# A change to a kernel

A Trainium2 kernel in raw Bass. Each change is traced through the code before it is run; then its result is given, and at the end why.

## The inputs

The reference program's inputs, by name, type and shape:

~~~text
x: float32 [6250, 256]
src: int32 [106250]
dst: int32 [106250]
edge_attr_256: float32 [106250, 256]
L0_gnn_W1: float32 [256, 512]
L0_gnn_b1: float32 [512]
L0_gnn_bn_gamma: float32 [512]
L0_gnn_bn_beta: float32 [512]
L0_gnn_W2: float32 [512, 256]
L0_gnn_b2: float32 [256]
L0_gnn_ln_w: float32 [256]
L0_gnn_ln_b: float32 [256]
L0_gnn_gn_w: float32 [256]
L0_gnn_gn_b: float32 [256]
L0_gnn_gn_ms: float32 [256]
L0_mix_W_qkv: float32 [256, 768]
L0_mix_b_qkv: float32 [768]
L0_mix_W_out: float32 [256, 256]
L0_mix_b_out: float32 [256]
L0_ffn_router_w: float32 [8, 256]
L0_ffn_w1: float32 [8, 682, 256]
L0_ffn_w2: float32 [8, 256, 682]
L0_ffn_w3: float32 [8, 682, 256]
~~~

## The kernel

This version passes the check below. Parts that the changes do not touch are left out, as marked.

~~~python
import math
from contextlib import ExitStack
import concourse.bass as bass
from concourse import mybir
F32 = mybir.dt.float32
F16 = mybir.dt.float16
I32 = mybir.dt.int32
ALU = mybir.AluOpType
ACT = mybir.ActivationFunctionType
AX = mybir.AxisListType
N = 6250
C = 256
E = 106250
CB = C // 128
TR = 125
NT = N // TR
HID = 2 * C
FB = HID // 128
# ... lines 19 to 22 left out
NB = -(-E // EB)
# ... lines 24 to 28 left out
HB = -(-H // 128)
HM = 128 * (HB - 1)
TAIL = H - HM
TAIL3 = 64
T3 = slice(TAIL3, TAIL3 + TAIL)
PAIRS = 2 * N
TAILS = 2 * CB * HM
W2S = TAILS + CB * 128
WL = W2S + HB * C
WP = WL // 2
PC = WL // 4
# ... lines 40 to 46 stand in the diff
LASTN = N - (PT - 1) * NP
MANY = 1024.0
ROW = C + 4
EPS = 1e-5
EPS_DIV = 1e-7
EPS_NORM = 1e-12
SX, SW, SG = 64.0, 256.0, 16.0
AHEAD = 3
SPLIT = TR // 16 * 16
MOVED = 32
def move_rows(eng, out, in_, sem):
# ... lines 58 to 76 left out
def build(nc, A, out):
    k = K()
    with ExitStack() as ctx:
        k.nc, k.A, k.out = nc, A, out
        k.sem = lambda name: ctx.enter_context(nc.semaphore(name))
        k.psum = [ctx.enter_context(nc.psum_tensor(f"bank{i}", [128, 512], F32)) for i in range(8)]
        def sb(name, shape, dt=F32, where=ctx):
            return where.enter_context(nc.sbuf_tensor(name, shape, dt))
        k.sb = sb
# ... lines 86 to 89 left out
        k.w_d = nc.dram_tensor("expert_weight_parts", (128, NX, 2, WL), F16, kind="Internal").ap()
        k.ident = sb("ident", [128, 128])
        k.ones = sb("ones", [128, 128])
        k.rwT = sb("router_wT", [128, CB, NX])
        k.consts = k.sem("consts_ready")
        k.eps = sb("eps", [128, 1])
        k.pool_turn = k.sem("pool_turn")
        k.CONST = 5
        k.LG = sb("logits", [TR, NT, NX])
        k.gsc = sb("norm_scale", [128, CB])
        k.gbi = sb("norm_bias", [128, CB])
# ... lines 101 to 108 stand in the diff
                    return early[-1]
                k.sem = early_sem
                tables(k, mid)
                with ExitStack() as st:
                    layernorm_stage(k, st)
                with ExitStack() as st:
                    edge_mix_stage(k, st)
                k.sem = lasting
                nc.clear_and_free_semaphores(early)
                nc.all_engine_barrier()
                with ExitStack() as st:
# ... lines 120 to 126 left out
def tables(k, st):
# ... lines 128 to 131 left out
    k.here = k.sb("in_first_tile", [128, NB], F32, st)
    k.next = k.sb("in_second_tile", [128, NB], F32, st)
    k.wk = k.sb("w_k", [128, CB, C], F32, st)
    k.wqv = k.sb("w_q_and_v_out", [128, CB, 2 * C], F32, st)
    k.wvo = k.sb("w_v_out", [128, CB, C], F32, st)
    k.bk = k.sb("b_k_rows", [128, C], F32, st)
    k.bvo = k.sb("b_v_out_rows", [128, C], F32, st)
    k.brow = k.sb("b_q_and_out_row", [1, 2 * C], F32, st)
    k.iota = k.sb("iota_window", [128, WIN], F32, st)
    k.GA = [k.sb(f"gathered{h}", [128, EK, C], F32, st) for h in range(2)]
# ... lines 142 to 147 stand in the diff
    for e in range(EK):
        pool.indirect_dma_start(out=rows[:, e, :], out_offset=None, in_=k.xn_d[:, :],
                                in_offset=bass.IndirectOffsetOnAxis(ap=k.src[:, b, e:e + 1], axis=0)).then_inc(done, 16)
def layernorm_stage(k, st):
    nc, sb, sem, A = k.nc, k.sb, k.sem, k.A
    G = 7
    NG = PT // G
    ON_ACT = 3
    NX_BUF = 3
    BANKS = 4
# ... lines 158 to 187 left out
    tab_in, w_in = sem("tables_in"), sem("weights_in")
# ... lines 189 to 192 left out
    bank = k.psum
    tile = lambda n, g: n * G + g
    valid = lambda n, g: rows_of(tile(n, g))
    with nc.Block() as block:
        @block.sync
        def _(sp):
            def load(n):
# ... lines 200 to 202 left out
                x, rows = X[n % NX_BUF], A["x"][n * G * NP:min(N, (n + 1) * G * NP), :]
                if n < NG - 1:
                    sp.dma_start(x[:, :, :], rows.rearrange("(g p) c -> p g c", g=G)).then_inc(x_in[n % NX_BUF], 16)
                else:
                    full = (G - 1) * NP
# ... lines 208 to 212 left out
            t = lambda name: A[name]
# ... lines 214 to 218 left out
            sp.dma_start(wqkv[:, :, :], t("L0_mix_W_qkv").rearrange("(b p) n -> p b n", p=128)).then_inc(w_in, 16)
            sp.dma_start(bq_row[:, :], t("L0_mix_b_qkv").partition_broadcast(128)).then_inc(w_in, 16)
            sp.dma_start(k.wout[:, :, :], t("L0_mix_W_out").rearrange("(b p) n -> p b n", p=128)).then_inc(w_in, 16)
            sp.dma_start(b_out_row[:, :], t("L0_mix_b_out").partition_broadcast(128)).then_inc(w_in, 16)
            sp.dma_start(rw[:, :], t("L0_ffn_router_w")).then_inc(w_in, 16)
            with nc.allow_non_contiguous_dma("one word of each channel"):
                sp.dma_start(bv_col[:, :], t("L0_mix_b_qkv")[2 * C:3 * C].rearrange("(b p) -> p b", p=128)).then_inc(w_in, 16)
# ... lines 226 to 228 left out
        def _(act):
            act.wait_ge(k.consts, k.CONST)
            for n in range(NG):
                h = n % 2
                act.wait_ge(var_done, n + 1)
                act.activation(std[h][:, :], mv[h][:, :, 1], ACT.Sqrt, bias=k.eps[:, :]).then_inc(std_done, 1)
                act.wait_ge(scale_done, n + 1)
                act.wait_ge(blank, 1)
                for g in range(G - ON_ACT, G):
                    v = valid(n, g)
                    last = act.activation(k.UTn[0:v, tile(n, g), :], X[n % NX_BUF][0:v, g, :], ACT.Identity,
                                          scale=rstd[h][0:v, g:g + 1], bias=nmr[h][0:v, g:g + 1])
                last.then_inc(xn_act, 1)
                for s, (g, w) in enumerate(STEPS):
                    m = n * NS + s
# ... lines 244 to 253 stand in the diff
            pool.memset(k.ident[:, :], 0.0)
            pool.memset(k.ones[:, :], 1.0).then_inc(k.consts, 1)
            pool.memset(k.eps[:, :], EPS).then_inc(k.consts, 1)
            pool.iota(k.iota[:, :], [[1, WIN]], base=0, channel_multiplier=0,
                      allow_small_or_imprecise_dtypes=True).then_inc(k.consts, 1)
            pool.iota(rank[:, :], [[0, 1]], base=0, channel_multiplier=1,
                      allow_small_or_imprecise_dtypes=True).then_inc(k.consts, 1)
            pool.memset(k.UTn[:, PT - 1:PT + 1, :], 0.0).then_inc(blank, 1)
            pool.drain()
            pool.affine_select(out=k.ident[:, :], in_=k.ident[:, :], compare_op=ALU.not_equal, fill=1.0,
                               base=0, pattern=[[-1, 128]], channel_multiplier=1).then_inc(k.consts, 1)
            def store(n):
                pool.wait_ge(xn_dve, n + 1)
                pool.wait_ge(xn_act, n + 1)
                rows, t = k.xn_d[n * G * NP:min(N, (n + 1) * G * NP), :], n * G
                if n < NG - 1:
                    pool.dma_start(rows.rearrange("(g p) c -> p g c", g=G), k.UTn[:, t:t + G, :]).then_inc(xn_st, 16)
                else:
                    full = (G - 1) * NP
# ... lines 273 to 277 left out
            pool.affine_select(out=k.dstl[:, NB - 1, :], in_=k.dstl[:, NB - 1, :], compare_op=ALU.is_ge, fill=0.5,
# ... lines 279 to 285 left out
        def _(dve):
# ... lines 287 to 312 left out
            def bases():
# ... lines 314 to 320 left out
                dve.tensor_scalar(k.btile[:, :], basei[0:1, 0, :], NP.bit_length() - 1, None, ALU.arith_shift_right)
                dve.tensor_scalar(basei[0:1, 1, :], basei[0:1, 0, :], NP - 1, None, ALU.bitwise_and)
# ... lines 323 to 328 left out
            def centred():
                dve.wait_ge(w_in, 16 * 6)
# ... lines 331 to 345 left out
            def locals_():
# ... lines 347 to 359 left out
                dve.tensor_scalar(wrapped[:, :, :], k.dstp[:, :, :], float(NP), float(-NP), ALU.is_ge, ALU.mult)
# ... lines 361 to 379 left out
            for n, work in enumerate((None, table_floats, bases, centred, turned_weights, locals_, products)):
# ... lines 381 to 384 left out
        def _(pe):
            pe.wait_ge(k.consts, k.CONST)
            def turn(n):
                pe.wait_ge(xn_dve, n + 1)
                pe.wait_ge(xn_act, n + 1)
                for s, (g, w) in enumerate(STEPS):
# ... lines 391 to 393 left out
                    for i in range(w):
                        v = valid(n, g + i)
                        for b in range(CB):
                            last = pe.transpose(bank[m % BANKS][:, i * C + b * NP:i * C + b * NP + v],
                                                k.UTn[0:v, tile(n, g + i), b * 128:(b + 1) * 128], k.ident[0:v, 0:v])
                    last.then_inc(tr_full, 1)
            def table_turns():
                for rows, at, done, count in ((dstf, 4, dst_turned, 1), (srcf, 6, src_turned, 2)):
                    pe.wait_ge(tab_f, count)
                    for e in range(EK):
                        last = pe.transpose(bank[at + e // 4][:, (e % 4) * NB:(e % 4 + 1) * NB],
                                            rows[:, :].rearrange("b (p k) -> b k p", k=EK)[:, e, :], k.ident[0:NB, 0:NB])
                    last.then_inc(done, 1)
            def base_rows():
# ... lines 408 to 411 left out
                pe.wait_ge(w_in, 16 * 6)
# ... lines 413 to 429 left out
            for n, work in enumerate((None, table_turns, base_rows, None, weight_products, None, None)):
# ... lines 431 to 433 left out
def edge_mix_stage(k, st):
    nc, sb, sem, A = k.nc, k.sb, k.sem, k.A
    two, three = range(2), range(3)
# ... lines 437 to 440 left out
    SEL = [sb(f"dst_select{h}", [128, EK, NP], F32, st) for h in three]
    XT = [sb(f"rows_in{h}", [128, C], F32, st) for h in two]
    KB = [sb(f"key{h}", [128, C], F32, st) for h in two]
# ... lines 444 to 446 left out
    VS = [sb(f"row_scaled{h}", [128, C + 1], F32, st) for h in two]
    K4 = [sb(f"key_fourth{h}", [128, C], F32, st) for h in two]
    Q2, Q4 = K2[0:2], K2[2]
    Q2T = [K4[h][:, :].rearrange("p (b n) -> p b n", b=CB) for h in two]
# ... lines 451 to 453 left out
    QD = [sb(f"query_scale{h}", [128, 1], F32, st) for h in two]
    RT = KB
    XS = [sb(f"node_rowsT{h}", [128, CB, NP], F32, st) for h in two]
    KX = sb("key_by_node", [128, CB, C + 1], F32, st)
    KXT = sb("key_by_nodeT", [128, CB, C], F32, st)
    nrow = sb("key_norm_row", [1, C], F32, st)
    knorm = sb("key_norms", [128, CB], F32, st)
    KW = sb("kv_out_weights", [128, CB, C], F32, st)
    WINP, KP, MP, NRM = k.psum[0:2], k.psum[2:4], k.psum[4:6], k.psum[6]
    QV, QTP, TP = k.psum[2:5], k.psum[5], k.psum[6:8]
# ... lines 464 to 470 stand in the diff
        "key_psum_full", "key_done", "key_squared_done", "row_scaled_done", "key_fourth_done", "key_rows_used"))
    kx_copied, kx_turned, kxt_copied, norm_std, kw_full, kw_ready = (sem(n) for n in (
        "key_by_node_copied", "key_by_node_turned", "key_by_nodeT_copied", "key_norm_std", "kv_out_full", "kv_out_ready"))
    qv_full, q2_done, q4_done, qn_done, qt_full, q2t_done, t_full, r_done = (sem(n) for n in (
        "query_value_full", "query_squared_done", "query_fourth_done", "query_norm_done", "queryT_full", "queryT_done",
        "mix_full", "residual_done"))
    xs_done = sem("node_rowsT_copied")
    stray_full, stray_out = sem("strays_summed"), sem("strays_copied")
    P1, P2 = 1, PT + 5
    FIN = PT + 3
# ... lines 481 to 483 left out
    ASK_BEGIN = -(-(P2 + 3) // SIX) * SIX
    ASK_END = (P2 + PT - 1) // SIX * SIX
# ... lines 486 to 488 left out
    def second_pass(b):
        t = b - P2
# ... lines 491 to 493 left out
    with nc.Block() as block:
        @block.sync
        def _(sp):
            def load(b):
# ... lines 498 to 500 left out
                sp.dma_start(EA[b % 3][:, :, :], A["edge_attr_256"][lo:lo + EB, :].rearrange("(p k) c -> p k c", k=EK)).then_inc(ea_in[b % 3], 16)
            def rows(t, again):
                v, n = rows_of(t), t + (PT if again else 0)
                if n >= 2:
                    if n - 2 < PT:
                        sp.wait_ge(rs_done, n - 1)
                    else:
                        sp.wait_ge(r_done, n - 2 - PT + 1)
                src = A["x"] if again else k.xn_d
                sp.dma_start(XT[n % 2][0:v, :], src[t * NP:t * NP + v, :]).then_inc(xt_in[n % 2], 16)
            def store(t):
# ... lines 512 to 517 stand in the diff
                if b + 2 < NB:
                    load(b + 2)
                if is_tile(b - P1):
                    rows(b - P1, False)
                if is_tile(b - P2):
# ... lines 523 to 532 stand in the diff
                if b >= AHEAD:
                    pool.wait_ge(added, b - AHEAD + 1)
                gather(k, pool, b, GA[b % AHEAD], g_in[b % AHEAD])
        @block.vector
        def _(dve):
            def select(b):
                if b > 1:
                    dve.wait_ge(win_full, b - 2)
                dve.tensor_tensor(SEL[b % 3][:, :, :], k.iota[:, :].unsqueeze(1).to_broadcast([128, EK, WIN]),
                                  k.dstp[:, b, :].unsqueeze(2).to_broadcast([128, EK, WIN]), ALU.is_equal)
            def add(b):
# ... lines 544 to 551 left out
            def into_tiles(b):
# ... lines 553 to 555 left out
                at = dve.value_load(k.btile[0:1, b:b + 1], min_val=0, max_val=PT - 1)
                for j, here in enumerate((k.here, k.next)):
                    u = k.UTn[:, bass.ds(at + j, 1), :].rearrange("p a c -> p (a c)")
# ... lines 559 to 599 left out
            def residual(t):
                v, h = rows_of(t), t % 2
                n = t + PT
                dve.wait_ge(q2_done, t + 1)
                if t >= 2:
                    dve.wait_ge(r_done, t - 1)
                dve.tensor_scalar(QD[h][0:v, :], QS[0:v, t:t + 1], EPS_DIV, EPS_NORM, ALU.add, ALU.mult)
                dve.drain()
                dve.wait_ge(qn_done, t + 1)
                dve.tensor_tensor(QD[h][0:v, :], QD[h][0:v, :], QN[0:v, t:t + 1], ALU.max)
                dve.drain()
                dve.reciprocal(QD[h][0:v, :], QD[h][0:v, :])
                dve.drain()
                dve.wait_ge(t_full, t + 1)
                dve.wait_ge(xt_in[n % 2], 16 * (n // 2 + 1))
                if t >= 2:
                    dve.wait_ge(r_out[h], 16 * (t // 2))
                dve.scalar_tensor_tensor(RT[h][0:v, :], TP[h][0:v, 0:C], QD[h][0:v, :], XT[n % 2][0:v, :], ALU.mult, ALU.add)
                dve.drain()
                dve.tensor_tensor(RT[h][0:v, :], RT[h][0:v, :], QV[t % 3][0:v, C:2 * C], ALU.add).then_inc(r_done, 1)
            select(0)
            for b in range(NB):
                add(b)
                if b >= LATER:
                    into_tiles(b - LATER)
                if is_tile(b - P2 - 2):
                    residual(b - P2 - 2)
                if is_tile(b - P1):
                    key(b - P1)
                if is_tile(b - P1 - 1):
# ... lines 630 to 639 stand in the diff
                act.wait_ge(added, b + 1)
                act.activation(EA[b % 3][:, :, :], EA[b % 3][:, :, :], ACT.Relu).then_inc(relu_done, 1)
            def squared(t):
                v = rows_of(t)
                act.wait_ge(kb_done, t + 1)
                if t >= 3:
                    act.wait_ge(kv_used, t - 2)
                act.activation(K2[t % 3][0:v, :], KB[t % 2][0:v, :], ACT.Square, accum_out=KS[t % 3][0:v, :]).then_inc(k2_done, 1)
            def fourth(t):
                v, h = rows_of(t), t % 2
# ... lines 650 to 661 left out
            def query_fourth(t):
                v, h = rows_of(t), t % 2
                act.wait_ge(q2_done, t + 1)
                if t >= 1:
                    act.wait_ge(q4_done, t)
                act.activation(Q4[0:v, :], Q2[h][0:v, :], ACT.Square, accum_out=QF[0:v, t:t + 1]).then_inc(q4_done, 1)
            def query_turned(t):
                v, h = rows_of(t), t % 2
                act.wait_ge(qt_full, t + 1)
                if t >= 2:
                    act.wait_ge(t_full, t - 1)
                act.activation(Q2T[h][:, :, 0:v], QTP[:, 0:C].rearrange("p (b n) -> p b n", b=CB)[:, :, 0:v], ACT.Copy).then_inc(q2t_done, 1)
            def query_norm(t):
                v = rows_of(t)
                act.wait_ge(q4_done, t + 1)
                act.activation(QN[0:v, t:t + 1], QF[0:v, t:t + 1], ACT.Sqrt).then_inc(qn_done, 1)
            def rowsT(n):
                if n >= 2:
                    if n - 2 < PT:
                        act.wait_ge(kp_full, n - 1)
# ... lines 682 to 690 stand in the diff
                    rowsT(b + 1 - P2 + PT)
                if is_tile(b - P2 - 1):
                    query_fourth(b - P2 - 1)
                    query_turned(b - P2 - 1)
                    query_norm(b - P2 - 1)
                if is_tile(b - P2):
                    query(b - P2)
                if is_tile(b - P1):
                    squared(b - P1)
                if is_tile(b - P1 - 1):
                    fourth(b - P1 - 1)
# ... lines 702 to 711 stand in the diff
            def scatter(b, j):
                if not first_two(b):
                    pe.wait_ge(evac, b - LATER + 1)
                pe.wait_ge(relu_done, b + 1)
                for e in range(EK):
                    last = pe.matmul(WINP[j % 2][:, 0:C], SEL[j % 3][:, e, :], EA[j % 3][:, e, :], start=e == 0, stop=e == EK - 1)
                last.then_inc(win_full, 1)
            def keys(t, j, v):
                h = j % 2
                pe.wait_ge(xs_done, t + 1)
                for c in range(CB):
                    last = pe.matmul(KP[h][0:v, 0:C], XS[h][:, c, 0:v], k.wk[:, c, :], start=c == 0, stop=c == CB - 1)
# ... lines 724 to 747 left out
            def query_value(t, j, v):
                if the_first(t):
                    pe.wait_ge(kw_ready, 1)
                if not (isinstance(t, int) and t < 3):
                    pe.wait_ge(r_done, t - 2)
                pe.wait_ge(xs_done, t + PT + 1)
                for c in range(CB):
                    pe.matmul(QV[j % 3][0:v, :], XS[(j + PT) % 2][:, c, 0:v], k.wqv[:, c, :], start=c == 0, stop=False)
                pe.matmul(QV[j % 3][0:v, :], k.ones[0:1, 0:v], k.brow[0:1, :], start=False, stop=True).then_inc(qv_full, 1)
            def query_turns(t, j, v):
                h = j % 2
                pe.wait_ge(q2_done, t + 1)
                for c in range(CB):
                    last = pe.transpose(QTP[:, c * NP:c * NP + v], Q2[h][0:v, c * 128:(c + 1) * 128], k.ident[0:v, 0:v])
                last.then_inc(qt_full, 1)
            def mixed(t, j, v):
                h = j % 2
                pe.wait_ge(q2t_done, t + 1)
                if the_first(t):
                    pe.wait_ge(stray_out, 1)
                for c in range(CB):
                    last = pe.matmul(TP[h][0:v, 0:C], Q2T[h][:, c, 0:v], KW[:, c, :], start=c == 0, stop=c == CB - 1)
                last.then_inc(t_full, 1)
            def turn(b):
                for t, work in ((b - P1, keys), (b - P1 - 2, key_sums), (b - P2, query_value), (b - P2 - 1, query_turns)):
                    if is_tile(t):
# ... lines 774 to 783 stand in the diff
                for j in range(SIX):
                    b = i * SIX + j
                    keys(b - P1, j - P1, NP)
                    key_sums(b - P1 - 2, j - P1 - 2, NP, False, False)
                    scatter(b, j)
            for b in range(KEY_END, ASK_BEGIN):
                turn(b)
            with pe.Fori(ASK_BEGIN // SIX, ASK_END // SIX) as i:
                for j in range(SIX):
                    b = i * SIX + j
                    query_value(b - P2, j - P2, NP)
                    query_turns(b - P2 - 1, j - P2 - 1, NP)
                    scatter(b, j)
                    mixed(b - P2 - 1, j - P2 - 1, NP)
            for b in range(ASK_END, NB):
                turn(b)
            for t in range(NB - P2 - 1, PT):
                query_turns(t, t, rows_of(t))
                mixed(t, t, rows_of(t))
def stray_stage(k, st):
    nc, sb, sem, A = k.nc, k.sb, k.sem, k.A
# ... lines 805 to 807 left out
    SEL = sb("stray_select", [128, EK, NP], F32, st)
# ... lines 809 to 820 left out
    with nc.Block() as block:
        @block.sync
        def _(sp):
            there_are = sp.value_load(k.strays[0:1, 0:1], min_val=0, max_val=E)
            with sp.If(there_are > 0):
                sp.dma_start(dsti[:, 0:NB - 1, :], A["dst"][0:(NB - 1) * EB].rearrange("(b p k) -> p b k", p=128, k=EK)).then_inc(dst_in, 16)
                sp.dma_start(dsti[:, NB - 1, :], A["dst"][LAST:E].rearrange("(p k) -> p k", k=EK)).then_inc(dst_in, 16)
                def load(b, lo):
                    sp.wait_ge(idx_ready, b + 1)
                    sp.dma_start(EA[:, :, :], A["edge_attr_256"][bass.ds(lo, EB), :].rearrange("(p k) c -> p k c", k=EK)).then_inc(ea_in, 16)
# ... lines 831 to 844 left out
        def _(dve):
            there_are = dve.value_load(k.strays[0:1, 0:1], min_val=0, max_val=E)
            with dve.If(there_are > 0):
# ... lines 848 to 859 left out
                def batch(b, lo):
# ... lines 861 to 868 left out
                    with dve.Fori(0, PT) as t:
                        for e in range(EK):
                            last = dve.tensor_scalar(SEL[:, e, :], k.iota[:, 0:NP], local[:, e:e + 1], None, ALU.is_equal)
                        last.then_inc(sel_done, 1)
                        dve.drain()
                        dve.tensor_scalar(local[:, :], local[:, :], float(NP), None, ALU.subtract)
# ... lines 875 to 882 left out
            with pe.If(there_are > 0):
                def batch(b, lo):
                    with pe.Fori(0, PT) as t:
                        pe.wait_ge(sel_done, b * PT + t + 1)
                        for e in range(EK):
                            last = pe.matmul(SUM[:, 0:C], SEL[:, e, :], MSG[:, e, :], start=e == 0, stop=e == EK - 1)
                        last.then_inc(sums_full, 1)
                batches(pe, batch)
def gnn_mlp_stage(k, st):
    nc, sb, sem, A = k.nc, k.sb, k.sem, k.A
# ... lines 893 to 902 stand in the diff
    ost = sb("out_stats", [128, CB, NC, 6], F32, st)
    hmv = sb("hidden_mv", [128, FB, 2], F32, st)
    omv = sb("out_mv", [128, CB, 2], F32, st)
# ... lines 906 to 913 stand in the diff
    ut_full, ut_done = sem("node_sumT_full"), sem("node_sumT_copied")
    UC = [sb(f"node_sumT{h}", [128, CB, UP], F32, st) for h in range(2)]
    TP = k.psum[6:8]
    gsum_in, gsum_out, empty, empty_out = sem("graph_sum_in"), sem("graph_sum_out"), sem("empty_row_ready"), sem("empty_rows_out")
    HP = [k.psum[0:2], k.psum[2:4]]
    OP = k.psum[4:6]
    GP = k.psum[6]
    NRAW = 3
    RAW = [sb(f"raw_weights{m}", [128, PC], F32, st) for m in range(NRAW)]
    PARTS = [sb(f"weight_parts{m}", [128, 2, PC], F16, st) for m in range(NRAW)]
    raw_in = [sem(f"raw_weights_in{m}") for m in range(NRAW)]
    parts_out = [sem(f"weight_parts_out{m}") for m in range(NRAW)]
    wt_hi, wt_lo = sem("weights_high"), sem("weights_low")
    TURNS = [*range(2, NU - 1), *range(NU + 2, NU + NC - 3)]
    def pieces_at(c):
        if c not in TURNS:
            return range(0)
        i = TURNS.index(c)
        return range(i * PIECES // len(TURNS), (i + 1) * PIECES // len(TURNS))
# ... lines 933 to 945 stand in the diff
                if n >= NRAW:
                    sp.wait_ge(wt_lo, n - NRAW + 1)
                at = n % 2 * PC
                sp.dma_start(RAW[n % NRAW][:, :], A["L0_ffn_w"][n // 2, :, at:at + PC]).then_inc(raw_in[n % NRAW], 16)
            def store(n):
# ... lines 951 to 956 stand in the diff
                store(n)
                if n + NRAW < PIECES:
                    load(n + NRAW)
            sp.wait_ge(empty_out, 16)
            for m in range(NRAW):
                sp.wait_ge(parts_out[m], 16 * len(range(m, PIECES, NRAW)))
        @block.gpsimd
        def _(pool):
# ... lines 965 to 971 stand in the diff
                for b in range(CB):
                    for j in range(-(-width(c) // NP)):
                        last = pe.transpose(TP[h][:, b * UP + j * NP:b * UP + (j + 1) * NP],
                                            k.UTn[:, 2 * c + j, b * 128:(b + 1) * 128], k.ident[:, :])
                last.then_inc(ut_full, 1)
            def up(c, h):
                w = width(c)
                pe.wait_ge(ut_done, c + 1)
                if c > 1:
                    pe.wait_ge(h_used, c - 1)
                for f in range(FB):
                    for b in range(CB):
                        last = pe.matmul(HP[h][f // 2][:, (f % 2) * UP:(f % 2) * UP + w], W1[:, b, f * 128:(f + 1) * 128],
                                         UC[h][:, b, 0:w], start=b == 0, stop=b == CB - 1)
                last.then_inc(h_full, 1)
            turn(0, 0)
# ... lines 988 to 994 stand in the diff
                for q in range(CB):
                    for f in range(FB):
                        last = pe.matmul(OP[h][:, q * CH:(q + 1) * CH], W2[:, f, q * 128:(q + 1) * 128], ACTV[h][:, f, :],
                                         start=f == 0, stop=f == FB - 1)
                last.then_inc(o_full, 1)
            pairs(pe, NC, down)
            for n, w in ((0, 2), (1, 2)):
                pe.wait_ge(gsum_in, n + 1)
                pe.matmul(GP[:, n * 2:n * 2 + w], k.ones[:, :], tmp[:, n, 0:w], start=True, stop=True).then_inc(gsum_out, 1)
        @block.scalar
        def _(act):
            act.wait_ge(col_in, 16 * 9)
            def weight_high(n):
# ... lines 1008 to 1011 left out
                act.activation(PARTS[m][:, 0, :], RAW[m][:, :], ACT.Copy, scale=SW).then_inc(wt_hi, 1)
            for c in range(NU):
                w = width(c)
                act.wait_ge(h_full, c + 1)
                for f in range(FB):
                    last = act.activation(HT[:, f, c * UP:c * UP + w], HP[c % 2][f // 2][:, (f % 2) * UP:(f % 2) * UP + w],
                                          ACT.Identity, bias=cols[:, 0, f:f + 1])
# ... lines 1019 to 1024 left out
            def activate(c, h):
# ... lines 1026 to 1029 left out
                for f in range(FB):
# ... lines 1031 to 1042 left out
        def _(dve):
# ... lines 1044 to 1048 left out
            def seen(c):
                dve.wait_ge(h_used, c + 1)
                for f in range(FB):
# ... lines 1052 to 1066 left out
            for f in range(FB):
# ... lines 1068 to 1073 left out
            dve.wait_ge(col_in, 16 * 9)
            dve.tensor_tensor(sc[:, 0, :], sc[:, 0, :], cols[:, 1, :], ALU.mult)
# ... lines 1076 to 1078 left out
            dve.tensor_tensor(sc[:, 1, :], cols[:, 2, :], sc[:, 1, :], ALU.subtract).then_inc(sc_done, 1)
            dve.sem_inc(o_used, 2)
            def copy_out(c, h):
# ... lines 1082 to 1084 left out
                for q in range(CB):
                    last = dve.tensor_scalar(k.UT[:, q, c * CH:(c + 1) * CH], OP[h][:, q * CH:(q + 1) * CH],
                                             outs[:, 0, q:q + 1], None, ALU.add)
# ... lines 1088 to 1096 left out
            b2, ln_w, ln_b, gn_w, gn_b, gn_ms = (outs[:, i, :] for i in range(6))
# ... lines 1098 to 1155 left out
def residual_stage(k, st):
    nc, sb, sem = k.nc, k.sb, k.sem
    G = 5
    NG = NT // G
    two = range(2)
    DEEP, OUT = 4, 3
    Z = [sb(f"activatedT{h}", [128, G, CB, TR], F32, st) for h in two]
    R = [sb(f"residual_in{m}", [TR, G, C], F32, st) for m in range(DEEP)]
    XN = [sb(f"tokens{m}", [TR, G, C], F32, st) for m in range(OUT)]
    XT = [sb(f"tokensT{h}", [128, G, CB, TR], F32, st) for h in two]
# ... lines 1166 to 1177 left out
    with nc.Block() as block:
# ... lines 1179 to 1198 left out
        def _(act):
# ... lines 1200 to 1204 left out
            def logits(n):
                act.wait_ge(lg_full, n + 1)
                act.activation(k.LG[:, n * G:(n + 1) * G, :], LP[0:TR, 0:G * NX].rearrange("p (g e) -> p g e", g=G),
                               ACT.Copy).then_inc(lg_done, 1)
            activate(0)
            activate(1)
            for n in range(NG):
# ... lines 1212 to 1216 left out
                for g in range(G):
                    act.wait_ge(xt_full, n * G + g + 1)
                    act.activation(XT[n % 2][:, g, :, :], XP[g % 2][:, 0:CB * TR].rearrange("p (b n) -> p b n", b=CB),
                                   ACT.Copy).then_inc(xt_free, 1)
# ... lines 1221 to 1284 left out
def moe_stage(k, st):
    W = k.sb("expert_weights", [128, NX, 2, WL], F16, st)
    te = k.sb("tile_expert", [1, FT + 1], I32, st)
    tef = k.sb("tile_expert_rows", [128, FT + 1], F32, st)
# ... lines 1289 to 1293 left out
    for lo, hi in ((0, USUAL), (USUAL, FT)):
        with ExitStack() as low:
            expert_stage(k, low, W, te, tef, used, lo, hi)
def dispatch_stage(k, st, W, te, tef, used):
    nc, sb, sem, A = k.nc, k.sb, k.sem, k.A
    two = range(2)
    GP = 5
    NG = NT * 2 // GP
    LANE = [sb(f"slot_lane_select{h}", [TR, GP, 128], F32, st) for h in two]
    COL = [sb(f"slot_column_token{h}", [TR, GP, SLOTS], F32, st) for h in two]
# ... lines 1304 to 1307 left out
    run = [T(f"running{h}", [128, NT, NX]) for h in two]
    cnt = [T(f"expert_ends{h}", [128, NX]) for h in two]
    tiles, tilesi, base = T("expert_tiles", [128, NX]), T("expert_tiles_i", [128, NX], I32), T("expert_base", [128, NX])
    tri, iof, iot, back = T("earlier_partition", [TR, TR]), T("iota_tiles", [128, FT + 1]), T("tile_past", [128, FT + 1, NX]), T("back_rank", [TR, NX])
# ... lines 1312 to 1316 left out
    w_in = sem("expert_weights_in")
# ... lines 1318 to 1321 left out
    with nc.Block() as block:
        @block.sync
        def _(sp):
            for e in range(NX):
                sp.dma_start(W[:, e, :, :], k.w_d[:, e, :, :]).then_inc(w_in, 16)
            sp.wait_ge(w_in, 16 * NX)
        @block.gpsimd
        def _(pool):
            pool.memset(tri[:, :], 1.0)
            pool.iota(back[:, :], [[-1, NX]], base=NX, channel_multiplier=0, allow_small_or_imprecise_dtypes=True).then_inc(ready, 1)
            pool.iota(iof[:, :], [[1, FT + 1]], base=0, channel_multiplier=0, allow_small_or_imprecise_dtypes=True).then_inc(ready, 1)
# ... lines 1333 to 1338 left out
            pool.affine_select(out=tri[:, :], in_=tri[:, :], compare_op=ALU.is_gt, fill=0.0, base=0,
                               pattern=[[1, TR]], channel_multiplier=-1).then_inc(ready, 1)
        @block.scalar
        def _(act):
            act.wait_ge(shifted, 1)
            act.activation(prob[:, :, :], prob[:, :, :], ACT.Exp).then_inc(exped, 1)
            with nc.allow_non_contiguous_dma("four words of each token"):
# ... lines 1346 to 1361 left out
        def _(dve):
# ... lines 1363 to 1398 left out
            for i, m in enumerate((m1, m2)):
# ... lines 1400 to 1416 left out
            ts(tiles[:, :], acc[:, NT - 1, :], TT - 1.0, None, ALU.add)
# ... lines 1418 to 1420 left out
            ts(tilesi[:, :], tilesi[:, :], TT.bit_length() - 1, None, ALU.arith_shift_right)
# ... lines 1422 to 1436 left out
            ts(base[:, :], base[:, :], float(TT), None, ALU.mult)
# ... lines 1438 to 1443 left out
            for i, (o, w) in enumerate(((oh1, w1), (oh2, w2))):
# ... lines 1445 to 1464 left out
            tt(iot[:, :, :], iof[:, :].unsqueeze(2).to_broadcast([128, FT + 1, NX]),
               ends[:, :].unsqueeze(1).to_broadcast([128, FT + 1, NX]), ALU.is_ge)
# ... lines 1467 to 1481 left out
def expert_stage(k, st, W, te, tef, used, lo, hi):
    nc, NTILES = k.nc, hi - lo
    sb = lambda name, *a: k.sb(f"{name}_{lo}", *a)
    sem = lambda name: k.sem(f"{name}_{lo}")
    two = range(2)
    TB = TT // 128
    JB = 512 // TT
    SN = HB // JB
    XG = [sb(f"rows{h}", [128, TB, ROW], F32, st) for h in two]
    X16 = [sb(f"rowsT_parts{h}", [128, 2, CB, TT], F16, st) for h in two]
    SIL = [sb(f"silu{s}", [128, 512], F32, st) for s in two]
    GF = [sb(f"gated{s}", [128, 512], F32, st) for s in two]
    G16 = [sb(f"gated_parts{h}", [128, 2, HB * TT], F16, st) for h in two]
    YS = [sb(f"expert_out{h}", [128, TB, C], F32, st) for h in two]
    gate = sb("row_gates", [128, NTILES + 1, TB], F32, st)
    gd = sb("gate_terms", [128, 2, TB], F32, st)
    xg_in = [sem(f"rows_in{h}") for h in two]
# ... lines 1499 to 1503 left out
    def reached(eng):
        if lo == 0:
            return ExitStack()
        return eng.If(eng.value_load(used[0:1, 0:1], min_val=0, max_val=FT) > lo)
    def tiles(eng, body):
        body(0, 0, False, False)
        body(1, 1, False, True)
        if NTILES // 2 > 1:
            with eng.Fori(1, NTILES // 2) as i:
                for h in two:
# ... lines 1514 to 1518 left out
    def halves(s):
        if s < SN - 1:
            return [(slice(0, 128), slice(0, 512), False)]
        return [(slice(0, 128), slice(0, 512 - TT), False), (T3, slice(512 - TT, 512), True)]
    with nc.Block() as block:
# ... lines 1524 to 1528 left out
        def _(pool):
            with reached(pool):
                for h in two:
                    pool.memset(G16[h][:, :, (HB - 1) * TT:HB * TT], 0.0).then_inc(g_blank, 1)
                def gather(i):
                    pool.wait_ge(x_done, i + 1)
                    for t in range(TB):
                        at = (lo + i) * TB + t
                        pool.indirect_dma_start(out=XG[i % 2][:, t, :], out_offset=None, in_=k.tok_d[:, :],
                                                in_offset=bass.IndirectOffsetOnAxis(ap=k.row_of[:, at:at + 1], axis=0)).then_inc(xg_in[i % 2], 16)
                def add(i):
# ... lines 1540 to 1543 left out
                    for t in range(TB):
                        at = (lo + i) * TB + t
                        pool.indirect_dma_start(out=k.acc_d[:, :], out_offset=bass.IndirectOffsetOnAxis(ap=k.sum_of[:, at:at + 1], axis=0),
# ... lines 1547 to 1555 left out
        def _(pe):
            with reached(pe):
                def turn(i, h):
                    pe.wait_ge(xg_in[h], (i - h) * (8 * TB) + 16 * TB)
                    pe.wait_ge(x_done, i + 2)
                    for b in range(CB):
                        for t in range(TB):
                            last = pe.transpose(XP[:, b * TT + t * 128:b * TT + (t + 1) * 128], XG[h][:, t, b * 128:(b + 1) * 128], k.ident[:, :])
                    last.then_inc(xt_full, 1)
                def hidden(i, h, s, e):
# ... lines 1566 to 1569 left out
                    for m, bank in ((0, H1[r]), (1, H3[r])):
                        for jj in range(JB):
                            if s == SN - 1 and jj == JB - 1:
                                if m == 1:
                                    continue
                                at, step = TAILS, 128
                            else:
                                at, step = m * CB * HM + (JB * s + jj) * 128, HM
                            n = 0
                            for b in range(CB):
                                for wp, xp in ((0, 0), (0, 1), (1, 0)):
                                    last = pe.matmul(bank[:, jj * TT:(jj + 1) * TT], w(e, wp, at + b * step, 128),
# ... lines 1582 to 1584 left out
                def down(i, h, e):
                    pe.wait_ge(g_lo, (i + 1) * SN)
                    pe.wait_ge(y_done, i + 1)
                    for t in range(TB):
                        n = 0
                        for j in range(HB):
                            for gp, wp in ((0, 0), (0, 1), (1, 0))[0:3 if j < HB - 1 else 2]:
                                last = pe.matmul(YP[h][:, t * C:(t + 1) * C], G16[h][:, gp, j * TT + t * 128:j * TT + (t + 1) * 128],
# ... lines 1593 to 1597 left out
                def tile(i, h, _, before):
                    e = expert_of(i)
                    eb = expert_of(i - 1) if before else None
                    for s in range(SN):
                        hidden(i, h, s, e)
                        if s == 0:
                            turn(i + 1, 1 - h)
                    if before:
                        down(i - 1, 1 - h, eb)
# ... lines 1607 to 1609 left out
        def _(act):
            with reached(act):
                def rows_high(i, h):
                    act.wait_ge(xt_full, i + 1)
                    act.activation(X16[h][:, 0, :, :], XP[:, :].rearrange("p (b n) -> p b n", b=CB), ACT.Copy, scale=SX).then_inc(x_hi, 1)
                def step(i, h, s):
                    r = (SN * h + s) % 2
                    act.wait_ge(h_full, i * SN + s + 1)
                    for at, cols, tail in halves(s):
                        last = act.activation(SIL[r][at, cols], H1[r][0:TAIL if tail else 128, cols], ACT.Silu, scale=1.0 / (SX * SW))
                    last.then_inc(silu_done, 1)
                    act.wait_ge(g_done, i * SN + s + 3)
                    for at, cols, tail in halves(s):
                        last = act.activation(G16[h][at, 0, s * 512 + cols.start:s * 512 + cols.stop], GF[r][at, cols], ACT.Copy)
                    last.then_inc(g_hi, 1)
                def out(i, h):
# ... lines 1626 to 1628 left out
                    for t in range(TB):
                        act.activation(YS[h][:, t, :], YP[h][:, t * C:(t + 1) * C], ACT.Copy,
# ... lines 1631 to 1635 left out
                def tile(i, h, before2, before):
                    for s in range(SN):
                        step(i, h, s)
                        if s == 0:
                            rows_high(i + 1, 1 - h)
                            if before2:
                                out(i - 2, h)
# ... lines 1643 to 1646 left out
        def _(dve):
            with reached(dve):
# ... lines 1649 to 1652 left out
                def rows_low(i, h):
# ... lines 1654 to 1657 left out
                    word = lambda n: XG[h][:, :, C + n]
                    flat = lambda a: a[:, bass.ds(i, 1), :].rearrange("p a t -> p (a t)")
                    dve.tensor_tensor(gd[:, 0, :], word(0), word(1), ALU.subtract)
                    dve.tensor_scalar(gd[:, 1, :], word(2), tef[:, bass.ds(i + lo, 1)], None, ALU.is_equal)
# ... lines 1662 to 1664 left out
                    dve.tensor_tensor(flat(gate), gd[:, 0, :], word(1), ALU.add)
                    dve.drain()
                    dve.sem_inc(x_done, 1)
                def step(i, h, s):
                    r = (SN * h + s) % 2
                    dve.wait_ge(silu_done, i * SN + s + 1)
                    for at, cols, tail in halves(s):
                        last = dve.scalar_tensor_tensor(GF[r][at, cols], (H1 if tail else H3)[r][at, cols], SG / (SX * SW), SIL[r][at, cols],
# ... lines 1673 to 1675 left out
                    for at, cols, tail in halves(s):
                        to = slice(s * 512 + cols.start, s * 512 + cols.stop)
                        low = G16[h][0:TAIL, 0, to] if tail else G16[h][at, 1, to]
                        last = dve.tensor_tensor(low, GF[r][at, cols], G16[h][at, 0, to], ALU.subtract)
                    last.then_inc(g_lo, 1)
                rows_low(0, 0)
                def tile(i, h, before2, before):
                    for s in range(SN):
                        step(i, h, s)
                        if s == 0:
                            rows_low(i + 1, 1 - h)
                tiles(dve, tile)
_INS = ['x', 'src', 'dst', 'edge_attr_256', 'L0_gnn_W1', 'L0_gnn_b1', 'L0_gnn_bn_gamma', 'L0_gnn_bn_beta', 'L0_gnn_W2',
        'L0_gnn_b2', 'L0_gnn_ln_w', 'L0_gnn_ln_b', 'L0_gnn_gn_w', 'L0_gnn_gn_b', 'L0_gnn_gn_ms', 'L0_mix_W_qkv',
        'L0_mix_b_qkv', 'L0_mix_W_out', 'L0_mix_b_out', 'L0_ffn_router_w', 'L0_ffn_w']
def lay_weights(np, w1, w2, w3):
    a = np.zeros((NX, 128, WL), np.float32)
    for m, w in enumerate((w1, w3)):
        for b in range(CB):
            wT = np.asarray(w)[:, :, b * 128:(b + 1) * 128].transpose(0, 2, 1)
            at = (m * CB + b) * HM
            a[:, :, at:at + HM] = wT[:, :, 0:HM]
            at = TAILS + b * 128 + m * TAIL3
            a[:, :, at:at + TAIL] = wT[:, :, HM:H]
# ... lines 1700 to 1705 left out
def kernel(**inputs):
# ... lines 1707 to 1716 left out
    out = nc.dram_tensor("out", (N + TT, C), F32, kind="ExternalOutput").ap()
# ... lines 1718 to 1720 left out
~~~

## The check

Each version is built for the chip and then run in the instruction-level simulator with its race detector on. The run must end, and the outputs must be finite and agree with the reference within bounds. A version can fail by a data race, a semaphore race, a deadlock, NaN or inf, wrong values, a read of memory that it has not written, or a refusal by the build. The simulator fills memory that was never written with NaN and refuses most reads of bytes that still belong to an earlier tile.

## Change 1, to the kernel above

~~~diff
--- before.py
+++ after.py
@@ -40,7 +40,8 @@
 PIECES = NX * WL // PC
 TT = 256
 FT = (PAIRS + NX * (TT - 1)) // TT
-USUAL = FT - 2
+USUAL = FT - 3
+FIRST = 7
 SLOTS = (FT + 1) * TT // 128
 NP = 128
 PT = -(-N // NP)
@@ -101,8 +102,18 @@
         with ExitStack() as big:
             k.UTn = sb("node_sum", [128, PT + 1, C], F32, big)
             k.UT = k.UTn[:, :, :].rearrange("p t c -> p (t c)")[:, 0:CB * N].rearrange("p (b n) -> p b n", b=CB)
+            k.XNA = sb("xnT_first", [128, FIRST, CB, NP], F32, big)
+            k.w1_in, k.col_in = k.sem("gnn_w1_in"), k.sem("gnn_columns_in")
+            k.r_out = [k.sem(f"residual_out{h}") for h in range(2)]
+            words = k.XNA[:, :, :, :].rearrange("p t b n -> p (t b n)")
+            at = CB * HID
+            k.W1 = words[:, 0:at].rearrange("p (b n) -> p b n", b=CB)
+            k.fill = words[:, at:at + TT // 128 * C].rearrange("p (t c) -> p t c", c=C)
+            at += TT // 128 * C
+            k.cols = words[:, at:at + 3 * FB].rearrange("p (i b) -> p i b", b=FB)
+            k.outs = words[:, at + 3 * FB:at + 3 * FB + 6 * CB].rearrange("p (i b) -> p i b", b=CB)
             with ExitStack() as mid:
-                k.XNT = sb("xnT", [128, PT, CB, NP], F32, mid)
+                k.XNB = sb("xnT_rest", [128, PT - FIRST, CB, NP], F32, mid)
                 lasting, early = k.sem, []
                 def early_sem(name):
                     early.append(nc.alloc_semaphore(name=name))
@@ -142,6 +153,8 @@
     k.g_in = [k.sem(f"gathered_in{h}") for h in range(2)]
     k.strays = k.sb("stray_count", [1, 1], I32, st)
     k.stray_col = k.sb("stray_counts", [128, 1], F32, st)
+def turned_tiles(k, t, n):
+    return k.XNA[:, t:t + n, :, :] if t < FIRST else k.XNB[:, t - FIRST:t - FIRST + n, :, :]
 def rows_of(t):
     return min(NP, N - t * NP)
 def gather(k, pool, b, rows, done):
@@ -244,10 +257,10 @@
                     act.wait_ge(tr_full, m + 1)
                     v = valid(n, g)
                     if v == NP:
-                        act.activation(k.XNT[:, tile(n, g):tile(n, g) + w, :, :].rearrange("p t b n -> p (t b n)"),
+                        act.activation(turned_tiles(k, tile(n, g), w).rearrange("p t b n -> p (t b n)"),
                                        bank[m % BANKS][:, 0:w * C], ACT.Copy).then_inc(tr_free, 1)
                     else:
-                        act.activation(k.XNT[:, tile(n, g), :, 0:v],
+                        act.activation(turned_tiles(k, tile(n, g), 1)[:, 0, :, 0:v],
                                        bank[m % BANKS][:, 0:C].rearrange("p (b n) -> p b n", b=CB)[:, :, 0:v], ACT.Copy).then_inc(tr_free, 1)
         @block.gpsimd
         def _(pool):
@@ -464,7 +477,7 @@
     STRAY = k.psum[7]
     ea_in = [sem(f"edge_attr_in{h}") for h in three]
     xt_in = [sem(f"rows_in_{h}") for h in two]
-    r_out = [sem(f"residual_out{h}") for h in two]
+    r_out = k.r_out
     added, relu_done, win_full, evac = (sem(n) for n in (
         "edges_added", "relu_done", "window_full", "window_added"))
     kp_full, kb_done, k2_done, rs_done, k4_done, kv_used = (sem(n) for n in (
@@ -512,6 +525,14 @@
                 v = rows_of(t)
                 sp.wait_ge(r_done, t + 1)
                 sp.dma_start(k.r_d[t * NP:t * NP + v, :], RT[t % 2][0:v, :]).then_inc(r_out[t % 2], 16)
+            def mlp_weights():
+                sp.wait_ge(xs_done, PT + FIRST)
+                sp.dma_start(k.W1, A["L0_gnn_W1"].rearrange("(b p) n -> p b n", p=128)).then_inc(k.w1_in, 16)
+                with nc.allow_non_contiguous_dma("one word a partition"):
+                    for i, name in enumerate(("L0_gnn_b1", "L0_gnn_bn_gamma", "L0_gnn_bn_beta")):
+                        sp.dma_start(k.cols[:, i, :], A[name].rearrange("(b p) -> p b", p=128)).then_inc(k.col_in, 16)
+                    for i, name in enumerate(("L0_gnn_b2", "L0_gnn_ln_w", "L0_gnn_ln_b", "L0_gnn_gn_w", "L0_gnn_gn_b", "L0_gnn_gn_ms")):
+                        sp.dma_start(k.outs[:, i, :], A[name].rearrange("(b p) -> p b", p=128)).then_inc(k.col_in, 16)
             load(0)
             load(1)
             for b in range(NB):
@@ -523,10 +544,10 @@
                     rows(b - P2, True)
                 if is_tile(b - P2 - 2):
                     store(b - P2 - 2)
+                if b - P2 == FIRST:
+                    mlp_weights()
             for t in range(NB - P2 - 2, PT):
                 store(t)
-            sp.wait_ge(r_out[0], 16 * ((PT + 1) // 2))
-            sp.wait_ge(r_out[1], 16 * (PT // 2))
         @block.gpsimd
         def _(pool):
             for b in range(1, NB):
@@ -630,10 +651,10 @@
                     scaled(b - P1 - 1)
                 if b == FIN:
                     finish_keys()
+            for t in range(NB - P2 - 2, PT):
+                residual(t)
             for b in range(NB - LATER, NB):
                 into_tiles(b)
-            for t in range(NB - P2 - 2, PT):
-                residual(t)
         @block.scalar
         def _(act):
             def relu(b):
@@ -682,9 +703,10 @@
                     else:
                         act.wait_ge(qv_full, n - 1 - PT)
                 v = rows_of(n % PT)
-                act.activation(XS[n % 2][:, :, 0:v], k.XNT[:, n % PT, :, 0:v], ACT.Copy).then_inc(xs_done, 1)
+                act.activation(XS[n % 2][:, :, 0:v], turned_tiles(k, n % PT, 1)[:, 0, :, 0:v], ACT.Copy).then_inc(xs_done, 1)
             for b in range(NB):
-                relu(b)
+                if b < NB - 1:
+                    relu(b)
                 if is_tile(b + 1 - P1):
                     rowsT(b + 1 - P1)
                 if is_tile(b + 1 - P2):
@@ -702,10 +724,8 @@
                 if b == FIN:
                     act.wait_ge(kx_turned, 1)
                     act.activation(knorm[:, :], NRM[:, C:C + CB], ACT.Sqrt).then_inc(norm_std, 1)
-            for t in range(NB - P2 - 1, PT):
-                query_fourth(t)
-                query_turned(t)
-                query_norm(t)
+            assert NB - P2 - 1 >= PT
+            relu(NB - 1)
         @block.tensor
         def _(pe):
             pe.matmul(STRAY[0:1, 0:1], k.stray_col[:, :], k.ones[:, 0:1], start=True, stop=True).then_inc(stray_full, 1)
@@ -774,10 +794,13 @@
                         work(t, t, rows_of(t), *((t == 0, t == PT - 1) if work == key_sums else ()))
                 if b == FIN:
                     key_weights()
-                scatter(b, b)
                 t = b - P2 - 1
+                if b < NB - 1:
+                    scatter(b, b)
                 if is_tile(t):
                     mixed(t, t, rows_of(t))
+                if b == NB - 1:
+                    scatter(b, b)
             for b in range(SIX):
                 turn(b)
             with pe.Fori(1, KEY_END // SIX) as i:
@@ -893,10 +916,8 @@
     UP = 2 * NP
     NU = -(-N // UP)
     width = lambda c: min(UP, N - c * UP)
-    W1 = sb("w1_gnn", [128, CB, HID], F32, st)
+    W1, cols, outs, fill = k.W1, k.cols, k.outs, k.fill
     W2 = sb("w2_gnn", [128, FB, C], F32, st)
-    cols = sb("hidden_columns", [128, 3, FB], F32, st)
-    outs = sb("out_columns", [128, 6, CB], F32, st)
     HT = sb("hiddenT", [128, FB, N], F32, st)
     ACTV = [sb(f"activated{h}", [128, FB, CH], F32, st) for h in range(2)]
     hst = sb("hidden_stats", [128, FB, NC, 6], F32, st)
@@ -906,8 +927,7 @@
     sc = sb("hidden_scale", [128, 2, FB], F32, st)
     tmp = sb("graph_terms", [128, 8, CB], F32, st)
     gs = sb("graph_sums", [128, 6], F32, st)
-    fill = sb("empty_row", [128, TT // 128, C], F32, st)
-    w_in, col_in = sem("gnn_weights_in"), sem("gnn_columns_in")
+    w2_in, col_in = sem("gnn_w2_in"), k.col_in
     h_full, h_used = sem("hidden_full"), sem("hidden_copied")
     std_in, std_out, sc_done = sem("bn_var_ready"), sem("bn_std_ready"), sem("bn_scale_ready")
     a_done, o_full, o_used = sem("activated_done"), sem("out_full"), sem("out_copied")
@@ -933,13 +953,7 @@
     with nc.Block() as block:
         @block.sync
         def _(sp):
-            sp.dma_start(W1[:, :, :], A["L0_gnn_W1"].rearrange("(b p) n -> p b n", p=128)).then_inc(w_in, 16)
-            sp.dma_start(W2[:, :, :], A["L0_gnn_W2"].rearrange("(b p) n -> p b n", p=128)).then_inc(w_in, 16)
-            with nc.allow_non_contiguous_dma("one word a partition"):
-                for i, name in enumerate(("L0_gnn_b1", "L0_gnn_bn_gamma", "L0_gnn_bn_beta")):
-                    sp.dma_start(cols[:, i, :], A[name].rearrange("(b p) -> p b", p=128)).then_inc(col_in, 16)
-                for i, name in enumerate(("L0_gnn_b2", "L0_gnn_ln_w", "L0_gnn_ln_b", "L0_gnn_gn_w", "L0_gnn_gn_b", "L0_gnn_gn_ms")):
-                    sp.dma_start(outs[:, i, :], A[name].rearrange("(b p) -> p b", p=128)).then_inc(col_in, 16)
+            sp.dma_start(W2[:, :, :], A["L0_gnn_W2"].rearrange("(b p) n -> p b n", p=128)).then_inc(w2_in, 16)
             sp.wait_ge(empty, 1)
             sp.dma_start(k.acc_d[N:N + TT, :].rearrange("(t p) c -> p t c", p=128), fill[:, :, :]).then_inc(empty_out, 16)
             def load(n):
@@ -951,6 +965,8 @@
                 sp.wait_ge(wt_lo, n + 1)
                 at = n % 4 * PC
                 sp.dma_start(k.w_d[:, n // 4, :, at:at + PC], PARTS[n % NRAW][:, :, :]).then_inc(parts_out[n % NRAW], 16)
+            sp.wait_ge(k.r_out[0], 16 * ((PT + 1) // 2))
+            sp.wait_ge(k.r_out[1], 16 * (PT // 2))
             for n in range(NRAW):
                 load(n)
             for n in range(PIECES):
@@ -965,7 +981,6 @@
             pool.memset(fill[:, :, :], 0.0).then_inc(empty, 1)
         @block.tensor
         def _(pe):
-            pe.wait_ge(w_in, 32)
             def turn(c, h):
                 if c > 1:
                     pe.wait_ge(ut_done, c - 1)
@@ -988,7 +1003,10 @@
             for c in range(NU):
                 if c + 1 < NU:
                     turn(c + 1, 1 - c % 2)
+                if c == 0:
+                    pe.wait_ge(k.w1_in, 16)
                 up(c, c % 2)
+            pe.wait_ge(w2_in, 16)
             def down(c, h):
                 pe.wait_ge(a_done, c + 1)
                 pe.wait_ge(o_used, c + 1)
~~~

### Trace

1. The hunks in order.
- Constants: `USUAL` goes from FT-2 to FT-3; `FIRST = 7` is new.
- `build`: `XNA` (7 tiles) in `big`, `XNB` (PT-7 tiles) in `mid`; `W1`, `fill`, `cols`, `outs` become views of `XNA`; `w1_in`, `col_in`, `r_out` become lasting semaphores.
- `turned_tiles` picks XNA or XNB; the layernorm writes and `rowsT` reads go through it.
- Edge sync queue: `mlp_weights` at `b - P2 == FIRST`; the final `r_out` waits leave.
- Edge vector queue: the tail `residual` precedes the tail `into_tiles`.
- Edge scalar queue: `relu(NB - 1)` goes last; an empty-looking tail loop becomes an assert.
- Edge tensor queue: at b = NB-1, `mixed` precedes `scatter`.
- MLP stage: allocations and loads removed, `w_in` split into `w1_in` and `w2_in`, `r_out` waits before `load`.

2. Sizes. PT = ceil(6250/128) = 49. `EK` is not printed. `table_turns` uses banks 4+e//4 and 6+e//4, which suggests EK = 8, so EB = 1024 and NB = 104. P2 = 54, P1 = 1. The assert NB-P2-1 = 49 >= 49 agrees with these numbers, so the removed scalar loop was range(49, 49), empty.

3. Do the views fit? XNA has 7·2·128 = 1792 words. W1 takes 1024, fill 2·256 = 512, cols 12, outs 12: 1560 in all. It fits, and the offsets are word aligned. Layernorm groups have G = 7, so no step of width w crosses tile 7. Tile 48 has v = 106 and goes to XNB[41], the last row.

4. Can `mlp_weights` overwrite tiles still to be read? `sp.wait_ge(xs_done, PT + FIRST)` waits for 56. `rowsT(n)` gives one each, n = 0..55; n = 55 is the second reading of tile 6. All readings of tiles 0..6 are complete. The scalar queue issues `rowsT(55)` at b = 59 and the sync queue waits at b = 61 with `load(63)` already issued, so no cycle arises.

5. Who waits for the new data? `pe.wait_ge(k.w1_in, 16)` precedes `up(0)`; `turn` reads only UTn and ident. `w2_in` is met before `down`. The scalar and vector queues both keep `col_in, 16 * 9`, with nine loads. `fill` is written by `pool.memset` under `empty`. These close.

6. Are the last residual stores still reading RT (= KB) when the memory is reused? By a stack count from the start of `mid`, KB lies near 130 KB. In the MLP stage W2, HT, ACTV (CH about 250), statistics and UC end near 120 KB, and RAW and PARTS follow. The new `r_out` waits (16·25 and 16·24) precede every RAW load. Some allocations and H are left out, so this is likely rather than proven. The semaphores are lasting and are not cleared with `early`.

7. `USUAL` changes the parity of both tile ranges. The printed part of `tiles` covers pairs; lines 1514 to 1518, which may serve an odd last tile, are left out. Nothing is concluded from it.

8. Does the tail of the edge stage deadlock? At b = 103 the tensor queue runs `query_turns(48)`, `mixed(48)`, `scatter(103)`. `mixed(48)` needs `q2t_done` 49, from `query_turned(48)`, which needs `qt_full` 49. The scalar queue no longer stops at relu(103) first. The vector queue's `residual(48)` needs `t_full` 49 and precedes the tail `into_tiles`; `scatter(103)` needs `evac` from `into_tiles(103-LATER)`, which is inside the loop. `residual(48)` needs `r_out[0]` at 16·24, from stores of even tiles up to 46. No cycle.

9. What protects the PSUM bank that `mixed` writes? It writes `TP[h]` with h = t % 2; TP is banks 6 and 7. `residual(t-2)` reads the same bank: `TP[h][0:v, 0:C]`. `mixed` itself waits only for `q2t_done` (and `stray_out` on the first trip). So the question is which line makes residual(t-2) finish before mixed(t).

A middle trip: t = 20, b = 75. `scatter(75)` comes first and waits `relu_done` 76. relu(75) waits `added` 76. `add(75)` follows, on the vector queue, the whole of trip 74, which contains `residual(74-56 = 18)`. The vector queue is FIFO, and residual 18 ends after waits and drains before its last instruction, whose `r_done` is its own. The older TP read thus lies before add(75). So scatter ahead of mixed carries the order.

10. The last trip: t = 48, b = 103. mixed(48) writes TP[0] = bank 6; `residual(46)` reads bank 6 on vector trip 102. The hunk puts mixed(48) before scatter(103), so the wait for relu 104 no longer stands before it. What else could order them?
- `query_value(48)` waits `r_done` t-2 = 46, which covers residuals 0..45 only.
- `scatter(102)` waits relu 103, hence `add(102)`, which precedes residual(46) on trip 102. Its `evac` wait names `into_tiles(102-LATER)`, also earlier in trip 102 than residual(46).
- `query_turns(48)` waits `q2_done` 49, given by the scalar queue's `query(48)` on trip 102, which follows relu(102) and `qv_full` 49.
- `query_turned(48)` waits `qt_full` 49 and `t_full` 47; neither comes from the vector queue. `query_fourth(48)` waits `q2_done` and `q4_done`.
- On trip 103 the scalar queue formerly met relu(103) first; this too was moved to the end.
No printed wait requires `r_done` 47. The body of `query` is in left-out lines; its operands (QV, Q2, QS) give no need for the residual of t-2, whose QV protection sits in `query_value`.

11. Could ordinary vector order rescue it? residual(46) waits `qn_done`, `t_full`, `xt_in` and `r_out[0]`, the last on a store; it may lag, while nothing holds the tensor queue. A late residual(46) would read bank 6 while or after mixed(48) overwrites it. The Trainium skill's PSUM page says that a tensor write and a vector read in one bank and quadrant are not arbitrated and must be guarded by semaphore. A detector that goes by ordering sees two unordered accesses, whatever the timing.

12. Tile 47 is unaffected: turn(102) still scatters before mixed(47), and the Fori bodies keep scatter first. Only the last trip loses the edge.

13. Weighing: the weight prefetch, views and deferred store waits hold as far as printed. The unordered write of TP[0] by mixed(48) against the read by residual(46) is the firm fault, met in the edge stage before the parity question in the expert stage. The forecast is a data race on PSUM bank 6; the remaining doubt is a wait inside the unseen `query`.

Verdict before the run: it fails with a data race (chance of passing: 22 in 100).

### Result

The version failed with a data race.

~~~text
PsumBankConflict: PSUM bank conflict (core 0): PE WRITE(bank6) and the earlier DVE READ(bank6) both use PSUM bank 6, partitions 0-31, and nothing orders them: the earlier instruction is DVE instruction #1345 and engine PE is only synchronized with DVE instructions through #1341.
Prior Instruction I-8598 : DVE TensorScalarPtr wait:S[residual_out0]>=368 out=[dt.float32@key0_set:[[256, 128], [1, 256]]] in=[dt.float32@bank6_set:[[512, 128], [1, 256]], dt.float32@query_scale0_set:[[1, 128], [1, 1]], dt.float32@rows_in1_set:[[256, 128], [1, 256]]] op0=AluOpType.mult reverse0=False op1=AluOpType.add reverse1=False apply_transpose=False is_tensor_scalar_addr=False is_scalar_tensor_tensor=True is_tensor_tensor_scan=False negate_second_output=False 
Current Instruction I-10668 :  PE Matmult wait:S[queryT_done]>=49 out=[dt.float32@bank6_set:[[512, 106], [1, 256]]] in=[dt.float32@kv_out_weights_set:[[512, 128], [1, 256]], dt.float32@key_fourth0_set:[[256, 128], [1, 106]]] start_tensor_calc=True stop_tensor_calc=False tile_size=(128, 128) tile_position=(0, 0) 
~~~

## Trying a fix

Step 10 found this. `residual_out0>=368` is 16·(46//2), so the DVE reader (#1345) is residual(46); `queryT_done>=49` with 106 rows is mixed(48), writing bank 6, while PE has DVE only through #1341. Only this trip runs `mixed` before `scatter`, so only it needs `r_done` 47.

~~~diff
--- before.py
+++ after.py
@@ -799,4 +799,6 @@
                     scatter(b, b)
                 if is_tile(t):
+                    if b == NB - 1:
+                        pe.wait_ge(r_done, t - 1)
                     mixed(t, t, rows_of(t))
                 if b == NB - 1:
~~~

For t = 48 the wait asks for 47 increments of `r_done`, the last from residual(46), whose read comes earlier on the same queue. That residual needs `t_full` 47, given by mixed(46) two trips before, so no cycle arises; residual(47) adds its increment after the counted ones. The remaining risk lies in what the race hid: the memory under the deferred stores and the odd tile count, which depends on left-out lines. Chance of passing: 80 in 100.

The patched version passed the check.

The pass confirms that PE lacked one order, and that waiting for `r_done` 47 supplies it without a deadlock; the patched version was not run on a chip. The patch cures the fault and keeps `mixed` ahead of `scatter` on the last trip. There `mixed(48)`, and `scatter(103)` behind it, wait for all of residual(46), including its last add. Putting `scatter(103)` first again, or `relu(NB - 1)` first again on the scalar queue, would also restore the order, but each takes back a part of the change.

## Why change 1 failed

The rule comes from the message and the Trainium skill's PSUM page: the hardware does not arbitrate a TensorE write against a VectorE read in one bank and quadrant, so software must order them. Before the change two paths carried the order through add(103). `scatter(b, b)` stood ahead of `mixed` and waited for relu(103). On the scalar queue relu(103) also stood ahead of `query_turned(48)`, whose `q2t_done` 49 `mixed(48)` waits for. The change moved both `scatter(103)` and relu(103) to the end, and either one left in place would still have ordered the pair. On hardware an overlap would raise an error and give wrong reads, and a later read would take overwritten data.

The trace in hindsight. Step 10 decided it, with step 9 supplying one of the two old edges through relu; the message confirms the bank, the tile pair and both engines. Step 9 missed that the `q2t_done` wait of `mixed` carried the same order, because relu came first on the scalar queue; step 10 noted that relu(103) had moved but did not say that this removed a second edge. Step 11's "nothing holds the tensor queue" is false as worded: mixed(48) waits `q2t_done` 49, but that wait does not carry residual(46). Step 10's "No printed wait requires `r_done` 47" is also too wide: `store(46)` and `rows(48, True)` on the sync queue and `residual(48)` on the vector queue wait for 47, but none of them leads to mixed(48). Step 2's EK = 8 was a guess, consistent with tile 48 falling on the last trip. Step 6's addresses and step 7's parity rested on left-out lines. The first result settles step 13's doubt: no unseen wait in `query` orders the pair. The patched version keeps the prefetch, the deferred store waits and `USUAL`, and it passed with them in the simulator, though no run tested any of them alone. No second fault showed.

To carry over. When a reordering moves one instruction ahead of another on an engine, list what the passed instruction's waits also protected, such as a bank reused two tiles later. Follow the waits that remain through the other engines, since they may carry the same order unless the change moved something there too. Check each changed trip by itself, since the other trips may still carry the order.
